# Pacing of the layer-0 row gathers on the GpSimd queue within each chunk

A Trainium2 kernel in raw Bass, reviewed for correctness before it was run.

## The reference

~~~python
import numpy as np
import jax
import jax.numpy as jnp
def _softmax(x, axis=-1):
    return jax.nn.softmax(x, axis=axis)
def _gelu(x):
    return jax.nn.gelu(x, approximate=True)
def _silu(x):
    return jax.nn.silu(x)
def _sigmoid(x):
    return jax.nn.sigmoid(x)
def _layernorm(x, axis=-1, eps=1e-05):
    m = jnp.mean(x, axis=axis, keepdims=True)
    v = jnp.var(x, axis=axis, keepdims=True)
    return (x - m) / jnp.sqrt(v + eps)
def _scatter_add(tgt, idx, src, axis=0):
    return tgt.at[idx].add(src)
def _segment_sum(src, seg, n):
    return jax.ops.segment_sum(src, seg, n)
kernel_name = 'mk_gnn_resnorm_d2_gnn_r32_2d070c'
def setup_inputs(seed: int=0):
    np.random.seed(seed)
    _w = jnp.asarray
    def _rec_inputs():
        import jax
        import jax.numpy as jnp
        _gk = jax.random.key(seed)
        x = -0.0005121 + 1.001 * jax.random.normal(jax.random.fold_in(_gk, 1), (3125, 64), jnp.float32)
        _s = jax.random.randint(jax.random.fold_in(_gk, 2), (25000,), 0, 3125, jnp.int32)
        _d = jax.random.randint(jax.random.fold_in(_gk, 3), (25000,), 0, 3125, jnp.int32)
        _loop = jnp.arange(3125, dtype=jnp.int32)
        src = jnp.concatenate([_s, _d, _loop])
        dst = jnp.concatenate([_d, _s, _loop])
        _o = jnp.argsort(dst, stable=True)
        src = src[_o]
        dst = dst[_o]
        edge_attr_3 = jax.random.uniform(jax.random.fold_in(_gk, 12), (53125, 3), jnp.float32, 0.0, 0.999999)
        edge_attr_64 = -8.16379e-05 + 0.999858 * jax.random.normal(jax.random.fold_in(_gk, 13), (53125, 64), jnp.float32)
        return (x, src, dst, edge_attr_3, edge_attr_64)
    x, src, dst, edge_attr_3, edge_attr_64 = _rec_inputs()
    def _L0_gnn_setup():
        import jax, jax.numpy as jnp
        import numpy as np
        N, E = (50000, 25000)
        C_IN, C_OUT, DIM, K = (64, 64, 3, 2)
        EPS = 1e-05
        def _spline_basis(edge_attr):
            D = edge_attr.shape[1]
            v = edge_attr * (K - 1)
            k0 = jnp.floor(v)
            frac = v - k0
            k0 = k0.astype(jnp.int32)
            bits = np.stack(np.unravel_index(np.arange(2 ** D), (2,) * D), axis=-1).astype(np.int32)
            bits_f = jnp.asarray(bits, dtype=edge_attr.dtype)
            w = jnp.where(bits_f[None] > 0, frac[:, None, :], 1.0 - frac[:, None, :])
            weights = jnp.prod(w, axis=-1)
            idx_d = jnp.clip(k0[:, None, :] + bits[None], 0, K - 1)
            radix = jnp.asarray(K ** np.arange(D), dtype=jnp.int32)
            idx = jnp.sum(idx_d * radix, axis=-1)
            return (weights, idx)
        key = jax.random.key(seed)
        k1, k2, k3, k4, k5 = jax.random.split(key, 5)
        x = jax.random.normal(k1, (N, C_IN), dtype=jnp.float32)
        edge_index = jax.random.randint(k2, (2, E), 0, N, dtype=jnp.int32)
        edge_attr = jax.random.uniform(k3, (E, DIM), dtype=jnp.float32)
        W = jax.random.normal(k4, (K ** DIM, C_IN, C_OUT), dtype=jnp.float32) * 0.05
        root = jax.random.normal(k5, (C_IN, C_OUT), dtype=jnp.float32) * 0.05
        gamma = jnp.ones((C_OUT,), dtype=jnp.float32)
        beta = jnp.zeros((C_OUT,), dtype=jnp.float32)
        return {'x': x, 'edge_attr': edge_attr, 'W': W, 'root': root, 'gamma': gamma, 'beta': beta, 'edge_index': edge_index}
    _L0_gnn_all = _L0_gnn_setup()
    _L0_gnn_in = {k: v for k, v in _L0_gnn_all.items() if k in ('W', 'root', 'gamma', 'beta')}
    del _L0_gnn_all
    def _L1_gnn_setup():
        import jax, jax.numpy as jnp
        import numpy as np
        N_NODES = 3125
        N_EDGES = 50000
        EMB = 64
        BN_EPS = 1e-05
        key = jax.random.key(seed)
        ks = jax.random.split(key, 8)
        node_feats = jax.random.normal(ks[0], (N_NODES, EMB), dtype=jnp.float32)
        edge_feats = jax.random.normal(ks[1], (N_EDGES, EMB), dtype=jnp.float32)
        src = jax.random.randint(ks[2], (N_EDGES,), 0, N_NODES, dtype=jnp.int32)
        dst = jax.random.randint(ks[3], (N_EDGES,), 0, N_NODES, dtype=jnp.int32)
        lim1 = 1.0 / np.sqrt(EMB)
        lim2 = 1.0 / np.sqrt(2 * EMB)
        W1 = jax.random.uniform(ks[4], (EMB, 2 * EMB), minval=-lim1, maxval=lim1, dtype=jnp.float32)
        b1 = jax.random.uniform(ks[5], (2 * EMB,), minval=-lim1, maxval=lim1, dtype=jnp.float32)
        W2 = jax.random.uniform(ks[6], (2 * EMB, EMB), minval=-lim2, maxval=lim2, dtype=jnp.float32)
        b2 = jax.random.uniform(ks[7], (EMB,), minval=-lim2, maxval=lim2, dtype=jnp.float32)
        bn_gamma = jnp.ones((EMB,), dtype=jnp.float32)
        bn_beta = jnp.zeros((EMB,), dtype=jnp.float32)
        return {'node_feats': node_feats, 'edge_feats': edge_feats, 'src': src, 'dst': dst, 'W1': W1, 'b1': b1, 'W2': W2, 'b2': b2, 'bn_gamma': bn_gamma, 'bn_beta': bn_beta}
    _L1_gnn_all = _L1_gnn_setup()
    _L1_gnn_in = {k: v for k, v in _L1_gnn_all.items() if k in ('W1', 'b1', 'W2', 'b2', 'bn_gamma', 'bn_beta')}
    del _L1_gnn_all
    return {'x': x, 'src': src, 'dst': dst, 'edge_attr_3': edge_attr_3, 'edge_attr_64': edge_attr_64, 'L0_gnn_W': _L0_gnn_in['W'], 'L0_gnn_root': _L0_gnn_in['root'], 'L0_gnn_gamma': _L0_gnn_in['gamma'], 'L0_gnn_beta': _L0_gnn_in['beta'], 'L1_gnn_W1': _L1_gnn_in['W1'], 'L1_gnn_b1': _L1_gnn_in['b1'], 'L1_gnn_W2': _L1_gnn_in['W2'], 'L1_gnn_b2': _L1_gnn_in['b2'], 'L1_gnn_bn_gamma': _L1_gnn_in['bn_gamma'], 'L1_gnn_bn_beta': _L1_gnn_in['bn_beta']}
def reference(x, src, dst, edge_attr_3, edge_attr_64, L0_gnn_W, L0_gnn_root, L0_gnn_gamma, L0_gnn_beta, L1_gnn_W1, L1_gnn_b1, L1_gnn_W2, L1_gnn_b2, L1_gnn_bn_gamma, L1_gnn_bn_beta):
    import jax
    import jax.numpy as jnp
    def _L0_gnn_ref(x, edge_attr, W, root, gamma, beta, edge_index):
        import jax, jax.numpy as jnp
        import numpy as np
        N, E = (50000, 25000)
        C_IN, C_OUT, DIM, K = (64, 64, 3, 2)
        EPS = 1e-05
        def _spline_basis(edge_attr):
            D = edge_attr.shape[1]
            v = edge_attr * (K - 1)
            k0 = jnp.floor(v)
            frac = v - k0
            k0 = k0.astype(jnp.int32)
            bits = np.stack(np.unravel_index(np.arange(2 ** D), (2,) * D), axis=-1).astype(np.int32)
            bits_f = jnp.asarray(bits, dtype=edge_attr.dtype)
            w = jnp.where(bits_f[None] > 0, frac[:, None, :], 1.0 - frac[:, None, :])
            weights = jnp.prod(w, axis=-1)
            idx_d = jnp.clip(k0[:, None, :] + bits[None], 0, K - 1)
            radix = jnp.asarray(K ** np.arange(D), dtype=jnp.int32)
            idx = jnp.sum(idx_d * radix, axis=-1)
            return (weights, idx)
        src, dst = (edge_index[0], edge_index[1])
        Etot = edge_attr.shape[0]
        S = W.shape[0]
        weights, idx = _spline_basis(edge_attr)
        B = jnp.zeros((Etot, S), dtype=x.dtype).at[jnp.arange(Etot)[:, None], idx].add(weights)
        xj = x[src]
        z = (B[:, :, None] * xj[:, None, :]).reshape(Etot, S * x.shape[1])
        msg = z @ W.reshape(S * x.shape[1], W.shape[2])
        agg = jax.ops.segment_sum(msg, dst, num_segments=x.shape[0])
        cnt = jax.ops.segment_sum(jnp.ones((Etot,), dtype=x.dtype), dst, num_segments=x.shape[0])
        out = agg / jnp.maximum(cnt, 1.0)[:, None] + x @ root
        mean = jnp.mean(out, axis=0)
        var = jnp.var(out, axis=0)
        y = (out - mean) * jax.lax.rsqrt(var + EPS) * gamma + beta
        return jax.nn.elu(y)
    def _L1_gnn_ref(node_feats, edge_feats, src, dst, W1, b1, W2, b2, bn_gamma, bn_beta):
        import jax, jax.numpy as jnp
        import numpy as np
        N_NODES = 3125
        N_EDGES = 50000
        EMB = 64
        BN_EPS = 1e-05
        n_nodes = node_feats.shape[0]
        msg = node_feats[src] + edge_feats
        agg = jax.ops.segment_sum(msg, dst, num_segments=n_nodes)
        h = jax.nn.relu(agg @ W1 + b1) @ W2 + b2
        mean = jnp.mean(h, axis=0)
        var = jnp.mean(jnp.square(h - mean), axis=0)
        h = (h - mean) * jax.lax.rsqrt(var + BN_EPS) * bn_gamma + bn_beta
        return h
    edge_index = jnp.stack([src, dst])
    x = _layernorm(x + _L0_gnn_ref(x, edge_attr_3, L0_gnn_W, L0_gnn_root, L0_gnn_gamma, L0_gnn_beta, edge_index), axis=-1)
    x = _layernorm(x + _L1_gnn_ref(x, edge_attr_64, src, dst, L1_gnn_W1, L1_gnn_b1, L1_gnn_W2, L1_gnn_b2, L1_gnn_bn_gamma, L1_gnn_bn_beta), axis=-1)
    return x
_drawn_inputs = setup_inputs
def setup_inputs(seed=0):
    import zlib
    import numpy as np
    out = dict(_drawn_inputs(seed))
    spreads = {'L0_gnn_gamma': (1.0, 0.2),
     'L0_gnn_beta': (0.0, 0.1),
     'L1_gnn_bn_gamma': (1.0, 0.2),
     'L1_gnn_bn_beta': (0.0, 0.1)}
    factors = {'L1_gnn_b1': 3.927, 'L1_gnn_b2': 8.0}
    for name, (base, spread) in spreads.items():
        noise = np.random.default_rng([zlib.crc32(name.encode()), seed]).standard_normal(out[name].shape)
        drawn = base * np.exp(spread * noise) if base else spread * noise
        out[name] = jnp.asarray(drawn.astype(out[name].dtype))
    for name, factor in factors.items():
        out[name] = (out[name] * factor).astype(out[name].dtype)
    return out
~~~

## The kernel before

This version passed the check below.

Parts that the change does not touch are left out, as marked.

~~~python
from contextlib import ExitStack
import concourse.bass as bass
from concourse import mybir
F32 = mybir.dt.float32
I32 = mybir.dt.int32
I16 = mybir.dt.int16
U8 = mybir.dt.uint8
F8 = mybir.dt.float8e4
BF16 = mybir.dt.bfloat16
ALU = mybir.AluOpType
ACT = mybir.ActivationFunctionType
AX = mybir.AxisListType
def gnn_two_layers(nc, x, src, dst, ea3, ea64, wk_d, root_d, gamma0, beta0,
                   w1_d, b1_d, w2_d, b2_d, gamma1, beta1, out):
    P = 128
    N, C = x.shape
    E = src.shape[0]
    NK = wk_d.shape[0]
    HID = w1_d.shape[1]
    D = ea3.shape[1]
    SLOTS = 4
    CH = 8
    T = -(-E // (P * CH * SLOTS)) * CH * SLOTS
    NCH = T // CH
    AHEAD = SLOTS
    STEP = 2
    IDXS = STEP * CH
    GATHERED = CH * 16
    WIN = 12
    KIN = NK + 1
    ZW = KIN * WIN
    RW = CH * WIN
    NR = -(-(N + WIN) // RW)
    NPAD = NR * RW
    PN = 125
    NT = N // PN
    TPB = 7
    NB = -(-NT // TPB)
    NQ = -(-NT // 4)
    FULL = E // P
    REST = E - FULL * P
    BLK = -(-T // P)
    LASTROWS = FULL - (BLK - 1) * P
    TB = T - (BLK - 1) * P
    GROUP = 2
    GWIN = 20
    PAIRS = NT * GWIN
    G = T // GROUP
    GPC = CH // GROUP
    NA = -(-(N + GWIN) // 4) * 4
    MB = 4
    AB = 4 * PN
    NAB = -(-N // AB)
    SPLIT = 3
    HIGH_BITS = -0x0F0F0F10
    COUNT_SCALE = 512.0
    NOWHERE = -8192.0
    MAGIC = 12582912.0
    EPS = 1e-5
    assert N == PN * NT and NB <= 4 and BLK == 4 and D == 3 and NK == 8 and NAB == 7
    assert 0 <= LASTROWS < TB and P == 2 * C and HID == P and FULL == T - 1 and GPC == MB
    ctx = ExitStack()
    with ctx:
        def sb(name, shape, dt=F32):
            return ctx.enter_context(nc.sbuf_tensor(name, shape, dt))
        def sem(name):
            return ctx.enter_context(nc.semaphore(name))
        adj = sb("adj", [P, NT, NA], U8)
        src_col = sb("src_col", [P, T + AHEAD * CH], I32)
        idx = sb("idx", [P, AHEAD * CH], I32)
        dst_col = sb("dst_col", [P, T])
        rel = sb("rel", [P, T + STEP * CH])
        comb = sb("comb", [P, T + STEP * CH])
        srcp = sb("srcp", [P, T + STEP * CH])
        missed_row = sb("missed_row", [P, 1])
        missed_any = sb("missed_any", [1, 2], I32)
        base_f = sb("base_f", [1, T + 1])
        base = sb("base", [1, T], I32)
        turn = sb("turn", [1, G], I32)
        basis = sb("basis", [P, T + STEP * CH, KIN])
        place = adj[:, :, :].rearrange("p t w -> p (t w)").bitcast(F32)
        sizes = [BLK * P * D, BLK * P, BLK * P, D * T * 2, T * 4, T, T, T, T, T, T,
                 BLK * P, BLK * P, N]
        ends = [sum(sizes[:n + 1]) for n in range(len(sizes))]
        lead = NT * NA // 4 - ends[-1]
        (ea3_rows, src_rows_f, dst_rows_f, w_lohi, w_pair, real, missed, missed2, srcf, srcj, steps_bad,
         src_rows, dst_rows, xt) = (
            place[:, lead + e - n:lead + e] for n, e in zip(sizes, ends))
        ea3_rows = ea3_rows.rearrange("p (b e d) -> p b e d", b=BLK, e=P)
        src_rows_f = src_rows_f.rearrange("p (b e) -> p b e", b=BLK)
        dst_rows_f = dst_rows_f.rearrange("p (b e) -> p b e", b=BLK)
        src_rows = src_rows.bitcast(I32).rearrange("p (b e) -> p b e", b=BLK)
        dst_rows = dst_rows.bitcast(I32).rearrange("p (b e) -> p b e", b=BLK)
        w_lohi = w_lohi.rearrange("p (d t s) -> p d t s", d=D, s=2)
        w_pair = w_pair.rearrange("p (t s) -> p t s", s=4)
        whot = sb("whot", [P, 2, CH, ZW])
        ohp = sb("ohp", [P, 2, CH, PN], BF16)
        pair = sb("pair", [P, 2, CH, PAIRS], BF16)
        rows = sb("rows", [P, SLOTS, CH, P])
        z_sb = sb("z_sb", [P, 2, CH, KIN, WIN])
        agg = sb("agg", [P, 2, NPAD])
        x_nm = sb("x_nm", [PN, NT, C])
        u = sb("u", [P, N])
        xt = xt[0:C, :]
        hid = rows[:, :, :, :].rearrange("p s t c -> p (s t c)")[:, 0:N]
        xroot = u[0:PN, 0:NT * C].rearrange("p (t c) -> p t c", c=C)
        ident = sb("ident", [P, P])
        ones = sb("ones", [P, P])
        iota_i = pair[:, 0, 0:2, :].rearrange("p t w -> p (t w)").bitcast(I32)
        iota_h = sb("iota_h", [P, PAIRS], I16)
        iota_f = sb("iota_f", [P, PN])
        hot = sb("hot", [P, CH, WIN])
        wk = sb("wk", [C, NK, C])
        root = sb("root", [C, C])
        w1 = sb("w1", [P, HID])
        w2 = sb("w2", [HID, C])
        b1 = sb("b1", [HID, 1])
        vecs = sb("vecs", [PN, 5, C])
        h = pair[0:PN, :, :, :].rearrange("p s t w -> p (s t w)").bitcast(F32)[:, 0:NT * C].rearrange(
            "p (t c) -> p t c", c=C)
        sq = whot[0:PN, :, :, :].rearrange("p s t w -> p (s t w)")[:, 0:NT * C].rearrange("p (t c) -> p t c", c=C)
        x1 = z_sb[0:PN, :, :, :, :].rearrange("p b t k w -> p (b t k w)")[:, 0:NT * C].rearrange(
            "p (t c) -> p t c", c=C)
        res = xroot
        bank_sums = pair[0:PN, :, :, :].rearrange("p s t w -> p (s t w)").bitcast(F32)[
            :, NT * C:NT * C + 2 * NB * C].rearrange("p (n b c) -> p n b c", n=2, b=NB)
        inv_cnt = sb("inv_cnt", [PN, NT])
        mean = sb("mean", [PN, C])
        var = sb("var", [PN, C])
        std = sb("std", [PN, C])
        scale = sb("scale", [PN, C])
        ln_sum = sb("ln_sum", [PN, NT])
        ln_mean = sb("ln_mean", [PN, NT])
        ln_var = sb("ln_var", [PN, NT])
        ln_std = sb("ln_std", [PN, NT])
        ln_rstd = sb("ln_rstd", [PN, NT])
        over = h.rearrange("p t c -> p (t c)").bitcast(I32)[:, 0:NA // 4]
        over_f = sq.rearrange("p t c -> p (t c)")[:, 0:NA // 4]
        over_row = sb("over_row", [PN, 1])
        fb_idx = sb("fb_idx", [P, 1], I32)
        fb_rel = sb("fb_rel", [P, 2])
        fb_hot = sb("fb_hot", [P, RW])
        fb_whot = rows[:, 1, :, :].rearrange("p t c -> p (t c)")[:, 0:CH * ZW].rearrange(
            "p (t k w) -> p t k w", k=KIN, w=WIN)
        table = basis[0:PN, :, :].rearrange("p t k -> p (t k)").bitcast(BF16)[:, 0:NT * SPLIT * C].rearrange(
            "p (t c) -> p t c", c=SPLIT * C)
        x1_dram = nc.dram_tensor("x1_scratch", (N, C), F32).ap()
        ps = ctx.enter_context(nc.psum_tensor("ps", [P, 8, 512], F32))
        z_ps, t_ps, m_ps = ps[:, 0:2, :], ps[:, 2:4, :], ps[:, 4:4 + MB, :]
        pads_set = sem("pads_set")
        src_loaded, dst_loaded, ea3_loaded = sem("src_loaded"), sem("dst_loaded"), sem("ea3_loaded")
        x_loaded, weights_loaded, vecs_loaded = sem("x_loaded"), sem("weights_loaded"), sem("vecs_loaded")
        pool_step = sem("pool_step")
        ident_ready, iota_ready, ones_ready = sem("ident_ready"), sem("iota_ready"), sem("ones_ready")
        src_f_ready, dst_f_ready = sem("src_f_ready"), sem("dst_f_ready")
        src_turned, dst_turned, ea3_turned = sem("src_turned"), sem("dst_turned"), sem("ea3_turned")
        src_col_ready, dst_col_ready, basis_in = sem("src_col_ready"), sem("dst_col_ready"), sem("basis_in")
        base_ready = sem("base_ready")
        base_spread, missed_ready, missed_summed, flag_ready = (
            sem("base_spread"), sem("missed_ready"), sem("missed_summed"), sem("flag_ready"))
        over_ready, over_summed, over_flag_ready = sem("over_ready"), sem("over_summed"), sem("over_flag_ready")
        xt_turned, xt_ready, xroot_done, xroot_ready = (
            sem("xt_turned"), sem("xt_ready"), sem("xroot_done"), sem("xroot_ready"))
        idx_ready = sem("idx_ready")
        begun = sem("begun")
        gathered = [sem(f"gathered{s}") for s in range(SLOTS)]
        ea_loaded = [sem(f"ea_loaded{s}") for s in range(SLOTS)]
        ea_rest_loaded = sem("ea_rest_loaded")
        hot_ready, whot_ready, oh_ready = sem("hot_ready"), sem("whot_ready"), sem("oh_ready")
        whot_used = sem("whot_used")
        z_done, zsb_ready = sem("z_done"), sem("zsb_ready")
        t_ready, added = sem("t_ready"), sem("added")
        m_ready = sem("m_ready")
        agg_done, adj_kept = sem("agg_done"), sem("adj_kept")
        fb_ea, fb_z, fb_zsb, fb_done = sem("fb_ea"), sem("fb_z"), sem("fb_zsb"), sem("fb_done")
        fb_fetched = [sem("fb0_fetched"), sem("fb1_fetched")]
        fb_idx_ready = [sem("fb0_idx_ready"), sem("fb1_idx_ready")]
        fb_w, fb_t = [sem("fb0_w"), sem("fb1_w")], [sem("fb0_t"), sem("fb1_t")]
        fb_step, fb_added = [sem("fb0_step"), sem("fb1_step")], [sem("fb0_added"), sem("fb1_added")]
        turned0, counts_turned = sem("turned0"), sem("counts_turned")
        counts_read, half_kept, halves_added = sem("counts_read"), sem("half_kept"), sem("halves_added")
        h_ready = [sem("h0_ready"), sem("h1_ready")]
        h_summed = [sem("h0_summed"), sem("h1_summed")]
        sq_summed = [sem("sq0_summed"), sem("sq1_summed")]
        sums_ready = [sem("sums0_ready"), sem("sums1_ready")]
        centred = [sem("centred0"), sem("centred1")]
        squared = [sem("squared0"), sem("squared1")]
        vars_ready = [sem("vars0_ready"), sem("vars1_ready")]
        var_ready = [sem("var0_ready"), sem("var1_ready")]
        std_ready = [sem("std0_ready"), sem("std1_ready")]
        y_ready, exp_ready = sem("y_ready"), sem("exp_ready")
        ln_centred = [sem("ln_centred0"), sem("ln_centred1")]
        ln_squared = [sem("ln_squared0"), sem("ln_squared1")]
        ln_var_ready = [sem("ln_var0_ready"), sem("ln_var1_ready")]
        ln_std_ready = [sem("ln_std0_ready"), sem("ln_std1_ready")]
        x1_ready, x1_stored, out_ready, out_stored = (
            sem("x1_ready"), sem("x1_stored"), sem("out_ready"), sem("out_stored"))
        table_ready, adj_summed = sem("table_ready"), sem("adj_summed")
        u_act_ready, u_dve_ready = sem("u_act_ready"), sem("u_dve_ready")
        hid_ps_ready, hid_ready, h1_ps_ready = sem("hid_ps_ready"), sem("hid_ready"), sem("h1_ps_ready")
        dve_step = sem("dve_step")
        block = ctx.enter_context(nc.Block())
        def upper_halves(a):
            lead = [slice(None)] * (len(a.shape) - 1)
            return a.bitcast(BF16)[(*lead, slice(1, None, 2))]
        def node_major(a):
            return a.rearrange("(t p) c -> p t c", p=PN)
        def quad_tiles(b):
            return range(4 * b, min(4 * b + 4, NT))
        def halves_of(b):
            ts = quad_tiles(b)
            bank, at = (b, 0) if b < NQ - 1 else (7, P)
            return ps[0:PN, bank, at:at + len(ts) * P].rearrange("p (t a c) -> p t a c", a=2, c=C)
        def bank_tiles(b):
            return range(b * TPB, min((b + 1) * TPB, NT))
        ea64_full = ea64[0:FULL * P, :].rearrange("(t p) c -> p t c", p=P)
        adj8 = adj[:, :, :].bitcast(F8)
        @block.sync
        def _(sp):
            sp.wait_ge(pads_set, 3)
            def load_rows(tile, d, loaded, per):
                lead = (BLK - 1) * P * P
                view = d if per == 1 else d.rearrange("e d -> (e d)")
                sp.dma_start(tile[:, 0:BLK - 1], view[0:lead * per].rearrange(
                    "(b r k) -> r b k", b=BLK - 1, r=P)).then_inc(loaded, 16)
                sp.dma_start(tile[0:LASTROWS, BLK - 1], view[lead * per:FULL * P * per].rearrange(
                    "(r k) -> r k", r=LASTROWS)).then_inc(loaded, 16)
                sp.dma_start(tile[LASTROWS:LASTROWS + 1, BLK - 1, 0:REST * per],
                             view[FULL * P * per:E * per].rearrange("(r k) -> r k", r=1)).then_inc(loaded, 16)
            load_rows(src_rows, src, src_loaded, 1)
            load_rows(dst_rows, dst, dst_loaded, 1)
            load_rows(ea3_rows[:, :, :, :].rearrange("p b e d -> p b (e d)"), ea3, ea3_loaded, D)
            sp.dma_start(x_nm[:, :, :], node_major(x)).then_inc(x_loaded, 16)
            sp.dma_start(root[:, :], root_d).then_inc(weights_loaded, 16)
            sp.dma_start(wk[:, :, :], wk_d.rearrange("k i o -> i k o")).then_inc(weights_loaded, 16)
            sp.dma_start(w1[0:C, :], w1_d).then_inc(weights_loaded, 16)
            sp.dma_start(w1[C:P, :], w1_d).then_inc(weights_loaded, 16)
            sp.dma_start(w2[:, :], w2_d).then_inc(weights_loaded, 16)
            sp.dma_start(b1[:, :], b1_d.rearrange("(p a) -> p a", a=1)).then_inc(weights_loaded, 16)
            for n, v in enumerate((gamma0, beta0, b2_d, gamma1, beta1)):
                sp.dma_start(vecs[:, n, :], v.rearrange("(a c) -> a c", a=1).to_broadcast([PN, C])
                             ).then_inc(vecs_loaded, 16)
            def load_ea(c, s):
                sp.wait_ge(z_done, c * 2 + 2)
                sp.dma_start(rows[:, s, :, C:P], ea64_full[:, bass.ds(c * CH, CH), :]).then_inc(ea_loaded[s], 16)
            with sp.Fori(0, NCH // SLOTS - 1) as i:
                for s in range(SLOTS):
                    load_ea(i * SLOTS + s, s)
            for s in range(SLOTS - 1):
                load_ea(NCH - SLOTS + s, s)
            sp.wait_ge(z_done, NCH * 2)
            sp.dma_start(rows[0:REST, SLOTS - 1, CH - 1, C:P], ea64[FULL * P:E, :]).then_inc(ea_rest_loaded, 16)
            sp.wait_ge(ea_rest_loaded, 16)
            sp.dma_start(rows[:, SLOTS - 1, 0:CH - 1, C:P], ea64_full[:, FULL - CH + 1:FULL, :]).then_inc(
                ea_loaded[SLOTS - 1], 16)
            sp.wait_ge(flag_ready, 1)
            flag = sp.value_load(missed_any[0:1, 0:1], min_val=0, max_val=1 << 30)
            with sp.If(flag > 0):
                sp.wait_ge(agg_done, 1)
                with sp.Fori(0, FULL) as t:
                    sp.wait_ge(fb_added[0], t * NR + 1)
                    sp.dma_start(rows[:, 0, 0, C:P], ea64[bass.ds(t * P, P), :]).then_inc(fb_ea, 16)
                sp.wait_ge(fb_added[0], FULL * NR + 1)
                sp.dma_start(rows[0:REST, 0, 0, C:P], ea64[FULL * P:E, :]).then_inc(fb_ea, 16)
            for b in range(NB):
                ts = bank_tiles(b)
                sp.wait_ge(out_ready, b + 1)
                sp.dma_start(node_major(out)[:, ts[0]:ts[-1] + 1, :],
                             res[:, ts[0]:ts[-1] + 1, :]).then_inc(out_stored, 16)
            sp.wait_ge(out_stored, 16 * NB)
        @block.gpsimd
        def _(pool):
            nc.gpsimd.memset(ident[:, :], 0.0).then_inc(pool_step, 1)
            nc.gpsimd.iota(iota_i[:, :], pattern=[[1, PAIRS]], base=0, channel_multiplier=0).then_inc(iota_ready, 1)
            pool.wait_ge(pool_step, 1)
            nc.gpsimd.affine_select(out=ident[:, :], in_=ident[:, :], compare_op=ALU.not_equal, fill=1.0,
                                    base=0, pattern=[[-1, P]], channel_multiplier=1).then_inc(ident_ready, 1)
            with nc.Fori(0, NCH // SLOTS, engines=[pool.engine], head_slot={pool.engine: 0}) as i:
                for s in range(SLOTS):
                    c = i * SLOTS + s
                    if s % STEP == 0:
                        pool.wait_ge(idx_ready, i * (SLOTS // STEP) + (s // STEP + 1))
                    pool.wait_ge(z_done, c * 2 + 2)
                    pool.sem_inc(begun, 1)
                    for t in range(CH):
                        pool.indirect_dma_start(
                            rows[:, s, t, 0:C], None, x,
                            bass.IndirectOffsetOnAxis(ap=idx[:, s * CH + t:s * CH + t + 1], axis=0)).then_inc(gathered[s], 16)
            def gather_again(of, layer):
                with pool.Fori(0, T) as t:
                    pool.wait_ge(fb_idx_ready[layer], t + 1)
                    pool.wait_ge(fb_added[layer], t * NR + 1)
                    pool.sem_inc(begun, 1)
                    pool.indirect_dma_start(
                        rows[:, 0, 0, 0:C], None, of,
                        bass.IndirectOffsetOnAxis(ap=fb_idx[:, 0:1], axis=0)).then_inc(fb_fetched[layer], 16)
            pool.wait_ge(flag_ready, 1)
            flag = pool.value_load(missed_any[0:1, 0:1], min_val=0, max_val=1 << 30)
            with pool.If(flag > 0):
                pool.wait_ge(agg_done, 1)
                gather_again(x, 0)
            pool.wait_ge(over_flag_ready, 1)
            flag1 = pool.value_load(missed_any[0:1, 1:2], min_val=0, max_val=1 << 30)
            with pool.If(flag1 > 0):
                pool.wait_ge(x1_stored, 16)
                gather_again(x1_dram, 1)
        @block.tensor
        def _(pe):
            pe.wait_ge(ident_ready, 1)
            def turn_rows(dstp, rows_of, turned):
                for b in range(BLK):
                    n = P if b < BLK - 1 else TB
                    last = nc.tensor.transpose(dstp[:, b * P:b * P + n], rows_of(b)[0:n, :], ident[0:n, 0:n])
                last.then_inc(turned, 1)
            pe.wait_ge(src_f_ready, 1)
            turn_rows(ps[:, 4, :], lambda b: src_rows_f[:, b, :], src_turned)
            pe.wait_ge(dst_f_ready, 1)
            turn_rows(ps[:, 5, :], lambda b: dst_rows_f[:, b, :], dst_turned)
            pe.wait_ge(ones_ready, 1)
            pe.wait_ge(src_col_ready, 1)
            pe.wait_ge(base_ready, 1)
            nc.tensor.matmul(ps[:, 6, 0:T], ones[0:1, :], base_f[0:1, 0:T], start=True, stop=True)
            nc.tensor.matmul(ps[:, 4, 0:T], ones[0:1, :], base_f[0:1, 1:T + 1],
                             start=True, stop=True).then_inc(base_spread, 1)
            pe.wait_ge(ea3_loaded, 48)
            for d in range(D):
                turn_rows(ps[:, (0, 1, 7)[d], :], lambda b: ea3_rows[:, b, :, d], ea3_turned)
            pe.wait_ge(missed_ready, 1)
            nc.tensor.matmul(ps[0:1, 5, 0:1], missed_row[:, 0:1], ones[:, 0:1],
                             start=True, stop=True).then_inc(missed_summed, 1)
            pe.wait_ge(x_loaded, 16)
            for g in range(-(-NT // 4)):
                if g >= 2:
                    pe.wait_ge(xt_ready, g - 1)
                for j in range(4 * g, min(4 * g + 4, NT)):
                    last = nc.tensor.transpose(t_ps[0:C, g % 2, (j % 4) * PN:(j % 4 + 1) * PN],
                                               x_nm[:, j, :], ident[0:PN, 0:PN])
                last.then_inc(xt_turned, 1)
            pe.wait_ge(xt_ready, -(-NT // 4))
            pe.wait_ge(basis_in, 1)
            pe.wait_ge(weights_loaded, 96)
            for b in range(NB):
                for j in bank_tiles(b):
                    last = nc.tensor.matmul(ps[0:PN, b, (j % TPB) * C:(j % TPB + 1) * C],
                                            xt[:, j * PN:(j + 1) * PN], root[:, :], start=True, stop=True)
            last.then_inc(xroot_done, 1)
            pe.wait_ge(xroot_ready, 1)
            pe.wait_ge(flag_ready, 1)
            def count_pairs(c, g, n, par=0):
                t = g * GROUP + n
                if n == 0:
                    if t % (CH // 2) == 0:
                        pe.wait_ge(oh_ready, c * 2 + (t // (CH // 2) + 1))
                    pe.wait_ge(adj_kept, c * GPC + (g + 1))
                return nc.tensor.matmul(m_ps[0:PN, g, 0:PAIRS], ohp[:, par, t, :], pair[:, par, t, :],
                                        start=(n == 0), stop=(n == GROUP - 1), skip_group_check=True)
            def carry_over(c, g, par):
                t = g * GROUP + GROUP - 1
                at = pe.value_load(bass.AP(turn, offset=c * GPC + g, ap=[[G, 1], [1, 1]]))
                nc.tensor.matmul(
                    m_ps[0:PN, (g + 1) % MB, 0:PAIRS].rearrange("p (j w) -> p j w", w=GWIN)[:, :, 0],
                    ohp[:, par, t, :],
                    bass.AP(pair, offset=at + (par * CH + t) * PAIRS, ap=[[2 * CH * PAIRS, P], [GWIN, NT]]),
                    start=False, stop=True, skip_group_check=True).then_inc(m_ready, 1)
            def sum_ea(par, z_of):
                nc.tensor.matmul(t_ps[C:P, par, RW:2 * RW], ident[:, C:P], z_of[:, :, NK, :],
                                 start=True, stop=True)
            def through_kernels(par, z_of, ready):
                for k in range(NK):
                    low = C * (k % 2)
                    last = nc.tensor.matmul(t_ps[low:low + C, par, 0:RW], wk[:, k, :], z_of[0:C, :, k, :],
                                            start=(k < 2), stop=(k >= NK - 2))
                last.then_inc(ready, 1)
            def count_edges(par, hot_of):
                return nc.tensor.matmul(t_ps[0:C, par, RW:2 * RW], upper_halves(ones[:, 0:C]),
                                        upper_halves(hot_of)[:, :, NK * WIN:ZW], start=True, stop=True)
            pe.wait_ge(t_ready, 2)
            count_pairs(0, 0, 0)
            count_pairs(0, 0, 1).then_inc(m_ready, 1)
            count_pairs(0, 1, 0)
            count_pairs(0, 1, 1)
            def chunk(i, s, first=False):
                c, par = i * SLOTS + s, s % 2
                prev = 1 - par
                pe.wait_ge(gathered[s], i * GATHERED + GATHERED)
                pe.wait_ge(ea_loaded[s], i * 16 + 16)
                pe.wait_ge(whot_ready, c + 1)
                for t in range(CH):
                    g, n = t // GROUP, t % GROUP
                    if n == 0:
                        carry_over(c, g, par)
                    if g + 2 < GPC:
                        count_pairs(c, g + 2, n, par)
                    else:
                        count_pairs(i * SLOTS + (s + 1), g + 2 - GPC, n, prev)
                    half = t // (CH // 2)
                    if t % (CH // 2) == 0:
                        pe.wait_ge(zsb_ready, c * 2 + (half + 1))
                    at = (t % (CH // 2)) * ZW
                    last = nc.tensor.matmul(z_ps[:, half, at:at + ZW], rows[:, s, t, :], whot[:, par, t, :],
                                            start=True, stop=True)
                    if t % (CH // 2) == CH // 2 - 1:
                        last.then_inc(z_done, 1)
                    if t == CH // 2 - 1 and not first:
                        pe.wait_ge(zsb_ready, c * 2 + 2)
                        sum_ea(prev, z_sb[:, prev, :, :, :])
                        through_kernels(prev, z_sb[:, prev, :, :, :], t_ready)
                pe.wait_ge(added, c * CH + CH)
                count_edges(par, whot[:, par, :, :]).then_inc(whot_used, 1)
            for s in range(SLOTS):
                chunk(0, s, first=(s == 0))
            with pe.Fori(1, NCH // SLOTS) as i:
                for s in range(SLOTS):
                    chunk(i, s)
            pe.wait_ge(zsb_ready, NCH * 2 + 2)
            sum_ea(1, z_sb[:, 1, :, :, :])
            through_kernels(1, z_sb[:, 1, :, :, :], t_ready)
            flag = pe.value_load(missed_any[0:1, 0:1], min_val=0, max_val=1 << 30)
            with pe.If(flag > 0):
                pe.wait_ge(agg_done, 1)
                with pe.Fori(0, T) as t:
                    with pe.Fori(0, NR) as r:
                        n = t * NR + r
                        pe.wait_ge(fb_fetched[0], t * 16 + 16)
                        pe.wait_ge(fb_ea, t * 16 + 16)
                        pe.wait_ge(fb_w[0], n + 1)
                        for half in range(2):
                            last = nc.tensor.matmul(
                                z_ps[:, half, 0:CH // 2 * ZW], rows[:, 0, 0, :],
                                fb_whot[:, half * (CH // 2):(half + 1) * (CH // 2), :, :].rearrange(
                                    "p w k n -> p (w k n)"), start=True, stop=True)
                        last.then_inc(fb_z, 1)
                        pe.wait_ge(fb_zsb, n + 1)
                        count_edges(0, fb_whot[:, :, :, :].rearrange("p w k n -> p w (k n)"))
                        sum_ea(0, z_sb[:, 0, :, :, :])
                        through_kernels(0, z_sb[:, 0, :, :, :], fb_t[0])
            pe.wait_ge(agg_done, 2)
            for b in range(NQ - 1):
                for j in quad_tiles(b):
                    last = nc.tensor.transpose(ps[0:PN, b, (j % 4) * P:(j % 4 + 1) * P],
                                               agg[:, 0, j * PN:(j + 1) * PN], ident[:, :])
                last.then_inc(turned0, 1)
                if b == 1:
                    nc.tensor.transpose(ps[0:PN, 7, P:2 * P], agg[:, 0, (NT - 1) * PN:N], ident[:, :])
                    for j in range(NT):
                        last = nc.tensor.transpose(ps[0:PN, 7, j:j + 1], agg[0:1, 1, j * PN:(j + 1) * PN],
                                                   ident[0:1, 0:1])
                    last.then_inc(counts_turned, 1)
            def batch_sums(layer):
                for n, (wait, ready) in enumerate(((h_summed, sums_ready), (sq_summed, vars_ready))):
                    for b in range(NB):
                        pe.wait_ge(wait[layer], b + 1)
                        last = nc.tensor.matmul(ps[0:PN, 6 + n, 0:C], ones[0:PN, 0:PN], bank_sums[:, n, b, :],
                                                start=(b == 0), stop=(b == NB - 1))
                    last.then_inc(ready[layer], 1)
            batch_sums(0)
            def adj_part(b, j):
                return adj8[0:PN, j, b * AB:min((b + 1) * AB, N)]
            def sum_part(b, low):
                return ps[low:low + C, b, 0:min(AB, N - b * AB)]
            for tb in range(NB):
                pe.wait_ge(table_ready, tb + 1)
                for j in bank_tiles(tb):
                    for b in range(NAB):
                        nc.tensor.matmul(ps[:, b, 0:min(AB, N - b * AB)], table[:, j, 0:P], adj_part(b, j),
                                         start=(j == 0), stop=False, skip_group_check=True)
            pe.wait_ge(over_ready, 1)
            nc.tensor.matmul(ps[0:1, 7, 0:1], missed_row[:, 0:1], ones[:, 0:1], start=True, stop=False)
            nc.tensor.matmul(ps[0:1, 7, 0:1], over_row[:, 0:1], ones[0:PN, 0:1],
                             start=False, stop=True).then_inc(over_summed, 1)
            for b in range(NAB):
                for j in range(NT):
                    last = nc.tensor.matmul(sum_part(b, C * (j % 2)), table[:, j, P:P + C], adj_part(b, j),
                                            start=False, stop=(j >= NT - 2), skip_group_check=True)
                last.then_inc(adj_summed, 1)
            pe.wait_ge(over_flag_ready, 1)
            flag1 = pe.value_load(missed_any[0:1, 1:2], min_val=0, max_val=1 << 30)
            with pe.If(flag1 > 0):
                with pe.Fori(0, T) as t:
                    with pe.Fori(0, NR) as r:
                        n = t * NR + r
                        pe.wait_ge(fb_fetched[1], t * 16 + 16)
                        pe.wait_ge(fb_w[1], n + 1)
                        nc.tensor.matmul(ps[C:P, 7, 0:RW], rows[:, 0, 0, 0:C], fb_hot[:, :],
                                         start=True, stop=True).then_inc(fb_t[1], 1)
            def hid_bank(b):
                return (7, 0)[b % 2]
            for b in range(NAB):
                n = min(AB, N - b * AB)
# ... lines 490 to 937 left out
_INS = ["x", "src", "dst", "edge_attr_3", "edge_attr_64", "L0_gnn_W", "L0_gnn_root", "L0_gnn_gamma",
        "L0_gnn_beta", "L1_gnn_W1", "L1_gnn_b1", "L1_gnn_W2", "L1_gnn_b2", "L1_gnn_bn_gamma", "L1_gnn_bn_beta"]
def kernel(**inputs):
# ... lines 941 to 945 left out
    for name in _INS:
        a = np.ascontiguousarray(inputs[name])
        arrays[f"in_{name}"] = a
        args.append(nc.dram_tensor(f"in_{name}", a.shape, mybir.dt.from_np(a.dtype), kind="ExternalInput").ap())
    out = nc.dram_tensor("out", inputs["x"].shape, F32, kind="ExternalOutput").ap()
# ... lines 951 to 954 left out
~~~

## The change

Each chunk issues eight indirect gathers of `x` rows back to back from GpSimd, which can put a long burst of descriptors in flight. The change adds `PACE = CH // 2` and makes GpSimd pause after every fourth gather. It resumes once the slot's own `gathered[s]` semaphore shows that all gathers of the chunk issued so far but one are complete. The queue thus stays busy with one gather outstanding while the backlog is bounded, and data and consumers are left as they were.

~~~diff
--- before.py
+++ after.py
@@ -25,8 +25,9 @@
     AHEAD = SLOTS
     STEP = 2
     IDXS = STEP * CH
     GATHERED = CH * 16
+    PACE = CH // 2
     WIN = 12
     KIN = NK + 1
     ZW = KIN * WIN
     RW = CH * WIN
@@ -285,8 +286,10 @@
                     for t in range(CH):
                         pool.indirect_dma_start(
                             rows[:, s, t, 0:C], None, x,
                             bass.IndirectOffsetOnAxis(ap=idx[:, s * CH + t:s * CH + t + 1], axis=0)).then_inc(gathered[s], 16)
+                        if t % PACE == PACE - 1:
+                            pool.wait_ge(gathered[s], i * GATHERED + t * 16)
             def gather_again(of, layer):
                 with pool.Fori(0, T) as t:
                     pool.wait_ge(fb_idx_ready[layer], t + 1)
                     pool.wait_ge(fb_added[layer], t * NR + 1)
~~~

## The check

The check is the build for the chip, then a run in the instruction-level simulator with its race detector on. The run must end, and the outputs must be finite and agree with the reference within bounds. The ways it can end:

A. it passes
B. a data race: two accesses to the same memory (SBUF, PSUM or DRAM) that nothing orders, a PSUM bank conflict among them
C. a semaphore race: a wait that different increments can meet, or an increment or clear that is not ordered with a wait and can change what the wait sees
D. deadlock or hang: instructions wait on each other for ever, whether the build finds the cycle, the simulator stops, or the run times out
E. NaN or inf turns up in an output or on the way
F. wrong values: finite, but they differ from the reference by more than the check allows
G. a read of memory that was never written or still holds another tile's data, or an access out of bounds
H. the build refuses the kernel: no space, an operand or instruction that the hardware rules do not allow, or a check of the builder such as low-precision accumulation
I. the chip stops the program with an error

## The review, before the run

The only new instructions are two waits per chunk on GpSimd, `pool.wait_ge(gathered[s], i * GATHERED + t * 16)`, at t = 3 and t = 7. No buffer, shape, address or arithmetic changes.

**Loop counts.** E = 53125, so T = 13 * 32 = 416, NCH = 52, and the loop runs 13 trips of four slots. Each slot receives 8 * 16 = 128 increments per trip, which is `GATHERED`. The highest total is 1664. The new thresholds are i*128 + 48 and i*128 + 112, and both lie below what has been issued by then (i*128 + 64 and i*128 + 128).

**Deadlock.** Each wait needs only gathers that GpSimd has already issued. Those gathers need no later GpSimd instruction to finish. PE's `pe.wait_ge(gathered[s], i * GATHERED + GATHERED)` still receives its full count. The `begun` increment precedes the gathers, as before. GpSimd runs later than it did, but no cycle arises.

**Data in `rows`.** GpSimd writes `rows[:, s, t, 0:C]`. PE reads the slot after the full 128. Reuse is held by `pool.wait_ge(z_done, c * 2 + 2)`. The new waits guard no data and remove no ordering. SP writes the other columns, `C:P`, under `ea_loaded[s]`. This is safe.

**Carry-over between trips.** On trip i, the `z_done` wait implies that PE consumed the slot's previous chunk, so PE had already seen i*128 on `gathered[s]`. No increment of the earlier trip remains outstanding when the new gathers start. The base of each threshold is sound.

**Build.** A dynamic wait value on GpSimd already occurs in `idx_ready` and `z_done`. Two more per slot should raise no operand or register problem.

**The semaphore itself.** This place deserves the least trust. At t = 3, four gathers are in flight on one semaphore, and together they will add 64. The wait asks for 48. If completions are not ordered, any three of the four can meet it: gathers 0, 1, 2, or 0, 1, 3, and so on. On the chip, partial counts of all four can also add up to 48, because each of the 16 engines posts its own +1.

At t = 7 the wait asks for 112. The first wait proved only 48 of the first 64, so one early gather may still be open beside the next four. Any seven of the eight can meet the second wait. No line orders one gather's completion after another's, since the four of each group are issued without a wait between them and the wait at t = 3 can be met by any three.

The Trainium skill's page "DMA: Bandwidth & Descriptors" says that DMAs on one queue are not ordered in completion. It also says that an intermediate count on a semaphore shared by DMAs in flight does not tell which one landed. Issue order on the GpSimd queue therefore does not rescue the threshold.

The visible older DMA waits avoid this form. `weights_loaded` is awaited at 96, its full six loads. `ea3_loaded` is awaited at 48, all three loads. `out_stored` is awaited at `16 * NB`. `gathered[s]` is read by PE only at the complete 128. The tail load in SP has its own `ea_rest_loaded` and a wait before the next DMA. A threshold of `(t + 1) * 16` would have kept that form, because it would need every increment issued so far. `t * 16` leaves exactly one increment free to be any of them.

The wait protects no data, so the values would come out right. A detector that looks at semaphores themselves should still object on the first trip, at slot 0, t = 3. The remaining doubt is whether it treats one GpSimd queue's completions as ordered, or ignores a wait that nothing depends on.

**Numerics and uninitialised reads.** Both are untouched by the change.

Chances: A 22%, B 2%, C 71%, D 2%, E 0.5%, F 0.5%, G 0.5%, H 1%, I 0.5%.

Forecast: C

## The result

The version failed with a semaphore race.

~~~text
SemaphoreRace: Pool (I-237) waits for semaphore $133 gathered0 >= 48, which can be met by Pool (I-221) (incremented it to 16), Pool (I-224) (incremented it to 32), Pool (I-227) (incremented it to 48) and also by Pool (I-224) (incremented it to 32), Pool (I-227) (incremented it to 48), Pool (I-230) (incremented it to 64): on hardware the wait may pass after either.
~~~

## The repair

A later version passed the same check. Against the failing version:

~~~diff
--- before.py
+++ after.py
@@ -19,20 +19,21 @@
     HID = w1_d.shape[1]
     D = ea3.shape[1]
     SLOTS = 4
     CH = 8
     T = -(-E // (P * CH * SLOTS)) * CH * SLOTS
     NCH = T // CH
     AHEAD = SLOTS
     STEP = 2
     IDXS = STEP * CH
-    GATHERED = CH * 16
     PACE = CH // 2
+    GATHERED_LAST = CH // PACE * 16
+    GATHERED = CH * 16 - GATHERED_LAST
     WIN = 12
     KIN = NK + 1
     ZW = KIN * WIN
     RW = CH * WIN
     NR = -(-(N + WIN) // RW)
     NPAD = NR * RW
     PN = 125
     NT = N // PN
     TPB = 7
@@ -159,18 +160,19 @@
         base_ready = sem("base_ready")
         base_spread, missed_ready, missed_summed, flag_ready = (
             sem("base_spread"), sem("missed_ready"), sem("missed_summed"), sem("flag_ready"))
         over_ready, over_summed, over_flag_ready = sem("over_ready"), sem("over_summed"), sem("over_flag_ready")
         xt_turned, xt_ready, xroot_done, xroot_ready = (
             sem("xt_turned"), sem("xt_ready"), sem("xroot_done"), sem("xroot_ready"))
         idx_ready = sem("idx_ready")
         begun = sem("begun")
         gathered = [sem(f"gathered{s}") for s in range(SLOTS)]
+        gathered_last = [sem(f"gathered_last{s}") for s in range(SLOTS)]
         ea_loaded = [sem(f"ea_loaded{s}") for s in range(SLOTS)]
         ea_rest_loaded = sem("ea_rest_loaded")
         hot_ready, whot_ready, oh_ready = sem("hot_ready"), sem("whot_ready"), sem("oh_ready")
         whot_used = sem("whot_used")
         z_done, zsb_ready = sem("z_done"), sem("zsb_ready")
         t_ready, added = sem("t_ready"), sem("added")
         m_ready = sem("m_ready")
         agg_done, adj_kept = sem("agg_done"), sem("adj_kept")
         fb_ea, fb_z, fb_zsb, fb_done = sem("fb_ea"), sem("fb_z"), sem("fb_zsb"), sem("fb_done")
@@ -278,23 +280,26 @@
                                     base=0, pattern=[[-1, P]], channel_multiplier=1).then_inc(ident_ready, 1)
             with nc.Fori(0, NCH // SLOTS, engines=[pool.engine], head_slot={pool.engine: 0}) as i:
                 for s in range(SLOTS):
                     c = i * SLOTS + s
                     if s % STEP == 0:
                         pool.wait_ge(idx_ready, i * (SLOTS // STEP) + (s // STEP + 1))
                     pool.wait_ge(z_done, c * 2 + 2)
                     pool.sem_inc(begun, 1)
                     for t in range(CH):
+                        last = t % PACE == PACE - 1
                         pool.indirect_dma_start(
                             rows[:, s, t, 0:C], None, x,
-                            bass.IndirectOffsetOnAxis(ap=idx[:, s * CH + t:s * CH + t + 1], axis=0)).then_inc(gathered[s], 16)
-                        if t % PACE == PACE - 1:
-                            pool.wait_ge(gathered[s], i * GATHERED + t * 16)
+                            bass.IndirectOffsetOnAxis(ap=idx[:, s * CH + t:s * CH + t + 1], axis=0)
+                        ).then_inc(gathered_last[s] if last else gathered[s], 16)
+                        if last:
+                            pool.wait_ge(gathered[s], i * GATHERED + (t + 1) // PACE * (PACE - 1) * 16)
+                            pool.sem_inc(begun, 1)
             def gather_again(of, layer):
                 with pool.Fori(0, T) as t:
                     pool.wait_ge(fb_idx_ready[layer], t + 1)
                     pool.wait_ge(fb_added[layer], t * NR + 1)
                     pool.sem_inc(begun, 1)
                     pool.indirect_dma_start(
                         rows[:, 0, 0, 0:C], None, of,
                         bass.IndirectOffsetOnAxis(ap=fb_idx[:, 0:1], axis=0)).then_inc(fb_fetched[layer], 16)
             pool.wait_ge(flag_ready, 1)
@@ -380,18 +385,19 @@
             pe.wait_ge(t_ready, 2)
             count_pairs(0, 0, 0)
             count_pairs(0, 0, 1).then_inc(m_ready, 1)
             count_pairs(0, 1, 0)
             count_pairs(0, 1, 1)
             def chunk(i, s, first=False):
                 c, par = i * SLOTS + s, s % 2
                 prev = 1 - par
                 pe.wait_ge(gathered[s], i * GATHERED + GATHERED)
+                pe.wait_ge(gathered_last[s], i * GATHERED_LAST + GATHERED_LAST)
                 pe.wait_ge(ea_loaded[s], i * 16 + 16)
                 pe.wait_ge(whot_ready, c + 1)
                 for t in range(CH):
                     g, n = t // GROUP, t % GROUP
                     if n == 0:
                         carry_over(c, g, par)
                     if g + 2 < GPC:
                         count_pairs(c, g + 2, n, par)
                     else:
~~~

## Which parts matter

Each of these was run through the same check:

- only the part of the repair at lines 28 to 30 (from `GATHERED = CH * 16`) of the failing version: failed with a semaphore race, as before
- only the part of the repair at lines 168 to 168 (from `ea_loaded = [sem(f"ea_loaded{s}") for s in range(SLOTS)]`) of the failing version: failed with a semaphore race, as before
- the repair without its part at lines 287 to 291 (from `pool.indirect_dma_start(`) of the failing version: failed with a semaphore race, as before
- the repair without its part at lines 389 to 389 (from `pe.wait_ge(ea_loaded[s], i * 16 + 16)`) of the failing version: failed with a data race ("RaceCondition: Single-core race (core 0) / READ(rows) without proper synchronization with prior op WRITE(rows) that updates gathered_last0 to 32, but this READ only waited on gathered_last0 >= 16. The prior op is SDMA packets on SWDGE queue 0 (qPoolDynamic) engines 0,1,2,3,4,5,6,7,8,9,10,11,12,13,14,15 (#7 on engine 0). / Prior Instruction I-248 :  PL DMACopy out=[dt.float32@rows_set+896:[[4096, 128], [1, 64]]] in=[dt.float32@in_x_set:[[64, 3125], [1, 64]], dt.int32@idx_set+7:[[32, 128], [1, 1]], R[Pool_last_index_246]] queue=qPoolDynamic mode=Copy oob_i")

## Why

**The fault.** Two facts cause it together. All eight gathers of a chunk increment one semaphore, through `.then_inc(gathered[s], 16)`. The added wait then asks for less than has been issued: `pool.wait_ge(gathered[s], i * GATHERED + t * 16)`.

At i = 0, slot 0, t = 3, four gathers have been issued and none has been awaited on Pool. Together they add 64, but the wait asks for 48. The tool names the four as I-221, I-224, I-227 and I-230, bringing `gathered0` to 16, 32, 48 and 64. These are the first four increments of that semaphore, so they are t = 0 to 3 of the first trip. The message gives two sets that meet 48: the first three gathers, or the last three. The wait therefore does not establish which gathers are done.

The wait at t = 7 asks for i * 128 + 112 when i * 128 + 128 has been issued. It has the same form. The tool reported only the first wait.

**The repair.** The Pool part sends every fourth gather (t = 3 and t = 7) to `gathered_last[s]` and the other three to `gathered[s]`. The waits become `i * GATHERED + (t + 1) // PACE * (PACE - 1) * 16`. That is i * 96 + 48 at t = 3 and i * 96 + 96 at t = 7. Each value is now everything issued on `gathered[s]` up to that point, so only one set of increments can meet it. The fourth gather of each group may stay in flight, uncounted by the wait, so the overlap is kept. This cures the ambiguity and does not merely silence the check.

The split obliges PE to wait on `gathered_last[s]`. `GATHERED` falls to 128 - 32 = 96, and PE gains `pe.wait_ge(gathered_last[s], i * GATHERED_LAST + GATHERED_LAST)`, with 32 per trip.

**What the runs decide.**
- The repair without its Pool part still failed with a semaphore race, so that part is needed.
- The constants alone, and the semaphore list alone, each failed as before. They supply the counts and the semaphores that the Pool part and the PE line use.
- The repair without the PE line failed with a data race on `rows`. The unguarded write brought `gathered_last0` to 32. Its offset 896 is 7 * 128, slot 0, t = 7. The PE line replaces the guard that the split took away and does not touch the original fault.

Keeping PE at 128 while only 96 arrive per trip on `gathered[s]` would leave it waiting for ever. This follows from the arithmetic; not run.

**Not settled.**
- The repair also adds `pool.sem_inc(begun, 1)` after each wait. It belongs to the same part as the reassignment, so no run isolates it, and no printed line waits on `begun`.
- The data-race message credits the read with `gathered_last0 >= 16`, although that version had no wait on `gathered_last0` in the printed code. The detector may infer the t = 3 gather from later ones on the same queue. The output does not say so.
- A threshold of `(t + 1) * 16` on the single semaphore would ask for every increment issued. It should remove the ambiguity, at the price of draining each burst; not run.

## On a chip

The ambiguity is real on a chip. The Trainium skill's page "DMA: Bandwidth & Descriptors" says that each of the 16 SDMA engines posts its own +1 and that an intermediate count does not tell which bytes have landed, so 48 could be twelve engines with four increments each and four engines with none. In this kernel it should not change the output, because by the code PE still waits for the full 128 before reading `rows`; only the meaning of the pacing wait is lost (not run on a chip).

## The review in hindsight

The forecast was right, and the deciding step was to compare each threshold with what had been issued: "At t = 3, four gathers are in flight on one semaphore, and together they will add 64. The wait asks for 48." The tool reported that wait, at that value. Setting the DMA waits that the review listed beside it, all at full counts, showed that this one departed from the file's own form.

The review was also right that the wait guards no data, and it did not let that close the question. It left 22% on a pass because it was unsure whether the detector treats one GpSimd queue as ordered or ignores a wait that protects nothing. The result shows that neither excused this wait.

The review was right that `(t + 1) * 16` keeps the form of a full count. It left unsaid that this threshold gives up the one outstanding gather that the change wanted to keep. The repair keeps it by counting the last gather of each group on a second semaphore.

## What to carry to other kernels

When a wait is added on a semaphore that several DMAs in flight increment, add up everything issued on it by that point. A threshold below that sum, but above what earlier waits have already proved, can be met by different sets, and the check refused such a wait here although it protects no data. To leave one DMA outstanding on purpose, count it on another semaphore, and then make sure that every reader of its data is ordered behind it too, as PE is here by its wait on that semaphore for everything issued on it by then: leaving that wait out turned the failure here into a data race.
